# A change to a kernel

A Trainium2 kernel in Tile for eight cores. Each change is traced through the code before it is run; then its result is given, and at the end why.

## The inputs

From the reference program:

~~~python
kernel_name = 'mk_prb_d1_jaxref_r4_e89807'
_drawn_inputs = setup_float32
def setup_float32(seed: int=0):
    np.random.seed(seed)
    _w = jnp.asarray
    def _L0_attn_setup():
        import jax, jax.numpy as jnp
        import numpy as np
        B, T, D, H, R = (1, 1024, 256, 16, 64)
        HD = D // H
        STD = 0.02
        def _low_rank_proj(x, a, b):
            mid = jnp.einsum('btd,hdr->bhtr', x, a)
            return jnp.einsum('bhtr,hrd->bhtd', mid, b)
        key = jax.random.key(0)
        ks = jax.random.split(key, 8)
        return {'hidden_states': jax.random.normal(ks[0], (B, T, D), jnp.float32), 'q_a': STD * jax.random.normal(ks[1], (H, D, R), jnp.float32), 'q_b': STD * jax.random.normal(ks[2], (H, R, HD), jnp.float32), 'k_a': STD * jax.random.normal(ks[3], (H, D, R), jnp.float32), 'k_b': STD * jax.random.normal(ks[4], (H, R, HD), jnp.float32), 'v_w': STD * jax.random.normal(ks[5], (D, D), jnp.float32), 'v_b': jnp.zeros((D,), jnp.float32), 'o_w': STD * jax.random.normal(ks[6], (D, D), jnp.float32), 'o_b': jnp.zeros((D,), jnp.float32)}
    _L0_attn_in = _L0_attn_setup()
    def _L0_ffn_setup():
        import jax, jax.numpy as jnp
        import numpy as np
        N_EXPERT_CAPACITY = 2
        key = jax.random.key(0)
        k1, k2, k3, k4 = jax.random.split(key, 4)
        B, S, D, E, F = (8, 256, 256, 8, 512)
        x = jax.random.normal(k1, (B, S, D), dtype=jnp.float32)
        choice_w = jax.random.uniform(k2, (E, D), dtype=jnp.float32, minval=-1.0, maxval=1.0) * (1.0 / np.sqrt(D))
        w1 = jax.random.uniform(k3, (E, D, F), dtype=jnp.float32, minval=-1.0, maxval=1.0) * (1.0 / np.sqrt(D))
        w2 = jax.random.uniform(k4, (E, F, D), dtype=jnp.float32, minval=-1.0, maxval=1.0) * (1.0 / np.sqrt(F))
        return {'x': x, 'choice_w': choice_w, 'w1': w1, 'w2': w2}
    _L0_ffn_in = _L0_ffn_setup()
    _d = {'L0_attn_hidden_states': _L0_attn_in['hidden_states'], 'L0_attn_q_a': _L0_attn_in['q_a'], 'L0_attn_q_b': _L0_attn_in['q_b'], 'L0_attn_k_a': _L0_attn_in['k_a'], 'L0_attn_k_b': _L0_attn_in['k_b'], 'L0_attn_v_w': _L0_attn_in['v_w'], 'L0_attn_v_b': _L0_attn_in['v_b'], 'L0_attn_o_w': _L0_attn_in['o_w'], 'L0_attn_o_b': _L0_attn_in['o_b'], 'L0_ffn_choice_w': _L0_ffn_in['choice_w'], 'L0_ffn_w1': _L0_ffn_in['w1'], 'L0_ffn_w2': _L0_ffn_in['w2']}
    _x0 = _d['L0_attn_hidden_states']
    _d['L0_attn_hidden_states'] = jax.random.normal(jax.random.fold_in(jax.random.key(0), 1), (16, 512, 256), dtype=_x0.dtype)
    del _x0
    return _d
def setup_float32(seed=0):
    import zlib
    import numpy as np
    out = dict(_drawn_inputs(seed))
    spreads = {'L0_attn_v_b': (0.0, 0.292), 'L0_attn_o_b': (0.0, 0.1)}
    factors = {'L0_attn_q_a': 8.0,
     'L0_attn_q_b': 8.0,
     'L0_attn_k_a': 8.0,
     'L0_attn_k_b': 8.0,
     'L0_attn_v_w': 4.8}
    for name, (base, spread) in spreads.items():
        noise = np.random.default_rng([zlib.crc32(name.encode()), seed]).standard_normal(out[name].shape)
        drawn = base * np.exp(spread * noise) if base else spread * noise
        out[name] = jnp.asarray(drawn.astype(out[name].dtype))
    for name, factor in factors.items():
        out[name] = (out[name] * factor).astype(out[name].dtype)
    return out
def setup_inputs():
    return {k: jnp.asarray(v).astype(jnp.bfloat16) for k, v in setup_float32(0).items()}
~~~

## The kernel

This version passes the check below.

~~~python
from concourse.libnrt import PhysicalAddress
from concourse.replica_groups import get_dma_mask_from_physical, logical_to_physical_core_id
from contextlib import ExitStack
from itertools import chain
import concourse.bass as bass
import concourse.tile as tile
from concourse import mybir
from concourse.masks import make_identity
F32 = mybir.dt.float32
BF = mybir.dt.bfloat16
I32 = mybir.dt.int32
U16 = mybir.dt.uint16
ACT = mybir.ActivationFunctionType
ALU = mybir.AluOpType
AX = mybir.AxisListType
CORES = ("core_a", "core_b", "hbm")
SHIFT = 26.0
def input_shard_spec():
    return {"L0_attn_hidden_states": (CORES, None, None)}
def kernel(tc, ins, outs):
    nc = tc.nc
    V, A, G, PE, SY = nc.vector, nc.scalar, nc.gpsimd, nc.tensor, nc.sync
    x = ins["L0_attn_hidden_states"]
    out = outs[0]
    NB = 2
    with (
        tc.sbuf_pool(name="cst", bufs=1) as cst,
        tc.sbuf_pool(name="wrk", bufs=2) as wrk,
        tc.sbuf_pool(name="ptp", bufs=12) as ptp,
        tc.psum_pool(name="psc", bufs=2) as psc,
        tc.psum_pool(name="psm", bufs=2) as psm,
        tc.psum_pool(name="psy", bufs=1) as psy,
        tc.tile_pool(name="drm", bufs=1, space=bass.MemoryType.DRAM) as drm,
    ):
        def sb(shape, dt, name):
            return cst.tile(shape, dt, name=name)
        early_cm = tc.sbuf_pool(name="early", bufs=1)
        early = early_cm.__enter__()
        def eb(shape, dt, name):
            return early.tile(shape, dt, name=name)
        def mps(shape, dt, name="mps"):
            return psm.tile(shape, dt, name=name, tag="mps")
        epst = sb([128, 1], F32, "epst")
        V.memset(epst[:], 1e-5)
        warm = sb([128, 1], F32, "warm")
        A.activation(warm[:], epst[:], ACT.Sqrt)
        x_sb = sb([128, 8, 256], BF, "x_sb")
        aT = {(nm, g): eb([128, 1, 1024], BF, f"aT{nm}{g}") for nm in "kq" for g in range(2)}
        def load_aT(nm, g):
            src = ins[f"L0_attn_{nm}_a"][:, :, :].flatten().rearrange("(m c) -> m c", c=128)
            SY.dma_start_transpose(out=aT[nm, g][:], in_=src[1024 * g : 1024 * g + 1024, :])
        qb = eb([128, 16, 2, 16], BF, "qb")
        kb = eb([128, 16, 2, 16], BF, "kb")
        G.memset(kb[:], 0.0)
        G.memset(qb[:], 0.0)
        vw = eb([128, 2, 256], BF, "vw")
        owT = sb([128, 2, 256], BF, "owT")
        cw = eb([8, 256], BF, "cw")
        vb = sb([128, 2], BF, "vb")
        ob = sb([128, 256], BF, "ob")
        w1 = sb([128, 8, 2, 512], BF, "w1")
        w2 = sb([128, 8, 4, 256], BF, "w2")
        xv = x[:, :, :].rearrange("b (t p) d -> p (b t) d", p=128)
        SY.dma_start(out=x_sb[:, 0:4], in_=xv[:, 0:4])
        for nm, t_ in (("k", kb), ("q", qb)):
            src = ins[f"L0_attn_{nm}_b"][:, :, :].rearrange("h r e -> r h e")
            for hh in range(2):
                A.dma_start(out=t_[64 * hh : 64 * hh + 64, :, hh], in_=src)
            load_aT(nm, 0)
        SY.dma_start(out=x_sb[:, 4:8], in_=xv[:, 4:8])
        A.dma_start(out=cw[:], in_=ins["L0_ffn_choice_w"][:, :])
        SY.dma_start(out=vw[:], in_=ins["L0_attn_v_w"][:, :].rearrange("(a p) i -> p a i", p=128))
        xT = eb([128, 2, 1024], BF, "xT")
        for b in range(NB):
            SY.dma_start_transpose(out=xT[:, :, 512 * b : 512 * b + 512], in_=x[b])
        load_aT("k", 1)
        load_aT("q", 1)
        SY.dma_start_transpose(out=owT[:], in_=ins["L0_attn_o_w"][:, :])
        with nc.allow_non_contiguous_dma(reason="512-byte bias vector"):
            A.dma_start(out=vb[:], in_=ins["L0_attn_v_b"][:].rearrange("(a p) -> p a", p=128))
        SY.dma_start(out=ob[:], in_=ins["L0_attn_o_b"][:].partition_broadcast(128))
        for e in range(8):
            SY.dma_start(out=w1[:, e], in_=ins["L0_ffn_w1"][e].rearrange("(p h) f -> p h f", h=2))
        SY.dma_start(out=w2[:, 0:4], in_=ins["L0_ffn_w2"][0:4].rearrange("e (a p) d -> p e a d", p=128))
        SY.dma_start(out=w2[:, 4:8], in_=ins["L0_ffn_w2"][4:8].rearrange("e (a p) d -> p e a d", p=128))
        ip_i = sb([128, 1], I32, "ip_i")
        G.iota(ip_i[:], pattern=[[0, 1]], base=0, channel_multiplier=1)
        f_i = eb([128, 32], I32, "f_i")
        G.iota(f_i[:], pattern=[[1, 32]], base=0, channel_multiplier=0)
        wz = eb([128, 512], BF, "wz")
        V.memset(wz[:], 0.0)
        ident = sb([128, 128], BF, "ident")
        make_identity(nc, ident[:])
        tmp_i = sb([128, 1], I32, "tmp_i")
        maskO = sb([128, 1], F32, "maskO")
        maskE = sb([128, 1], F32, "maskE")
        tmp_i3 = sb([128, 1], I32, "tmp_i3")
        head4 = sb([128, 1], F32, "head4")
        mask4 = sb([128, 4], F32, "mask4")
        shb = sb([128, 1], F32, "shb")
        G.memset(shb[:], -SHIFT)
        vpad = sb([128, NB * 4, 16, 32], BF, "vpad")
        identf = sb([128, 128], F32, "identf")
        make_identity(nc, identf[:])
        ones = sb([128, 128], BF, "ones")
        G.memset(ones[:], 1.0)
        se_i = eb([128, 8], I32, "se_i")
        G.iota(se_i[:], pattern=[[-16, 8]], base=0, channel_multiplier=1)
        sel = sb([128, 2, 8], BF, "sel")
        G.memset(sel[:], 0.0)
        iota_p = sb([128, 1], F32, "iota_p")
        tmp_i2 = sb([128, 1], I32, "tmp_i2")
        c1 = sb([128, 1], F32, "c1")
        same8 = eb([128, 32], F32, "same8")
        bd_i = eb([128, 128], I32, "bd_i")
        G.iota(bd_i[:], pattern=[[1, 128]], base=128, channel_multiplier=-1)
        rep16 = sb([128, 128], BF, "rep16")
        cc_i = eb([128, 8], I32, "cc_i")
        G.iota(cc_i[:], pattern=[[1, 8]], base=0, channel_multiplier=0)
        s4 = eb([128, 2], I32, "s4")
        s4f = eb([128, 2], F32, "s4f")
        maskc = sb([128, 8], F32, "maskc")
        gt = sb([128, 8, 8, 2], BF, "gt")
        tk_i = eb([128, 4], I32, "tk_i")
        G.iota(tk_i[:], pattern=[[128, 4]], base=-256, channel_multiplier=1)
        q8 = eb([128, 1], I32, "q8")
        q8f = eb([128, 1], F32, "q8f")
        st = sb([128, 8, 6], F32, "st")
        mv = sb([128, 8, 2], F32, "mv")
        rstd = sb([128, 8], F32, "rstd")
        xn = sb([128, 8, 256], BF, "xn")
        va = sb([128, 8], F32, "va")
        si = sb([128, 8], I32, "si")
        sq = sb([128, 8], F32, "sq")
        def stats(i):
            V.bn_stats(st[:, i], x_sb[:, i])
            V.bn_aggr(mv[:, i], st[:, i])
        def newton(b):
            bs = slice(4 * b, 4 * b + 4)
            V.tensor_scalar(va[:, bs], mv[:, bs, 1], 1e-5, None, ALU.add)
            yield
            V.tensor_scalar(si[:, bs], va[:, bs].bitcast(I32), 1, None, ALU.logical_shift_right)
            yield
            V.tensor_scalar(rstd[:, bs].bitcast(I32), si[:, bs], -1.0, float(0x5F3759DF), ALU.mult, ALU.add)
            yield
            for _ in range(3):
                V.tensor_tensor(sq[:, bs], rstd[:, bs], rstd[:, bs], ALU.mult)
                yield
                V.scalar_tensor_tensor(sq[:, bs], sq[:, bs], -0.5, va[:, bs], ALU.mult, ALU.mult)
                yield
                V.scalar_tensor_tensor(rstd[:, bs], sq[:, bs], 1.5, rstd[:, bs], ALU.add, ALU.mult)
                yield
        def dsl(ap2, H):
            return ap2.rearrange("p (m h) -> p h m", h=2)[:, H]
        xnT = sb([128, 2, 1024], BF, "xnT")
        def xpose(src, dst, b, e0, e1):
            tp = mps([128, 2, 512], BF)
            for i in range(4):
                for H in range(2):
                    PE.transpose(tp[:, H, 128 * i : 128 * i + 128], dsl(src[:, b * 4 + i], H), ident[:])
            sl = slice(512 * b, 512 * b + 512)
            if e0 is e1 is A:
                A.copy(dst[:, :, sl], tp[:])
            else:
                for H, e in enumerate((e0, e1)):
                    if e is A:
                        A.copy(dst[:, H, sl], tp[:, H])
                    else:
                        V.tensor_copy(dst[:, H, sl], tp[:, H])
        WT = {}
        def w_fold(nm, g, tag, eng):
            b_ = kb if nm == "k" else qb
            wp = psy.tile([128, 8, 2, 16], F32, name="wp", tag=tag) if tag else mps([128, 8, 2, 16], F32)
            for h in range(8):
                PE.matmul(
                    wp[:, h],
                    lhsT=aT[nm, g][:, 0, 128 * h : 128 * h + 128],
                    rhs=b_[:, 8 * g + h],
                    start=True, stop=True,
                )
            w_ = sb([128, 2, 8, 16], BF, f"W{nm}{g}")
            src = wp[:].rearrange("p h a e -> p a h e")
            if eng is A:
                A.copy(w_[:], src)
            else:
                V.tensor_copy(w_[:], src)
            for H in range(2):
                WT[nm, g, H] = w_[:, H].rearrange("p h e -> p (h e)")
        qT = sb([128, 2, 1024], BF, "qT")
        kM = sb([128, 4, 2, 1024], BF, "kM")
        MORD = (0, 2, 1, 3)
        def proj_qk(b, g, qeng=None, between=lambda: None):
            for nm in ("k", "q"):
                pp = mps([128, 512], F32)
                for H in range(2):
                    PE.matmul(pp[:], lhsT=WT[nm, g, H], rhs=xnT[:, H, 512 * b : 512 * b + 512], start=(H == 0), stop=(H == 1))
                sl = slice(512 * b, 512 * b + 512)
                if nm == "q":
                    if qeng is A:
                        A.copy(qT[:, g, sl], pp[:])
                    else:
                        V.tensor_copy(qT[:, g, sl], pp[:])
                else:
                    kt = wrk.tile([128, 512], BF, name="kt")
                    A.copy(kt[:], pp[:])
                    between()
                    for m in MORD:
                        V.tensor_scalar(kM[:, m, g, sl], kt[:], mask4[:, m : m + 1], None, ALU.mult)
        vT = sb([128, 2, 256], BF, "vT")
        def lps(shape, dt):
            return psy.tile(shape, dt, name="lps", tag="L")
        cwT = sb([128, 2, 8], BF, "cwT")
        sew = sb([128, 8], F32, "sew")
        order = tc.manual_schedule(
            engines={mybir.EngineType.PE, mybir.EngineType.Activation, mybir.EngineType.DVE, mybir.EngineType.Pool}
        )
        order.__enter__()
        V.tensor_scalar(tmp_i[:], ip_i[:], 16, None, ALU.bitwise_and)
        V.tensor_scalar(tmp_i3[:], ip_i[:], 4, 3, ALU.logical_shift_right, ALU.bitwise_and)
        V.tensor_scalar(tmp_i2[:], ip_i[:], 7, None, ALU.bitwise_and)
        V.tensor_scalar(q8[:], ip_i[:], 31, 3, ALU.bitwise_and, ALU.logical_shift_right)
        V.tensor_scalar(f_i[:], f_i[:], 3, None, ALU.logical_shift_right)
        V.tensor_scalar(maskO[:], tmp_i[:], 16.0, None, ALU.is_equal)
        V.tensor_scalar(maskE[:], tmp_i[:], 0.0, None, ALU.is_equal)
        V.tensor_copy(head4[:], tmp_i3[:])
        V.tensor_scalar(c1[:], tmp_i2[:], 1.0, None, ALU.add)
        V.tensor_copy(q8f[:], q8[:])
        for m in range(4):
            V.tensor_scalar(mask4[:, m : m + 1], head4[:], float(m), None, ALU.is_equal)
        V.tensor_scalar(same8[:], f_i[:], q8f[:], None, ALU.is_equal)
        dm = psc.tile([128, 2, 512], F32, name="dm", tag="sc")
        def warmup(n):
            for i in range(n):
                PE.matmul(dm[:, i % 2], lhsT=wz[:, 0:128], rhs=wz[:], start=True, stop=True, skip_group_check=True)
        warmup(10)
        for i in range(4):
            stats(i)
        A.activation(sq[:, 0:4], mv[:, 0:4, 1], ACT.Sqrt, bias=epst[:])
        V.tensor_scalar(iota_p[:], ip_i[:], 1.0, None, ALU.add)
        for par in range(2):
            V.tensor_scalar(sel[:, par, par::2], se_i[:, par::2], 16.0 - 32.0 * par, None, ALU.is_equal)
        V.tensor_scalar(bd_i[:], bd_i[:], 15, None, ALU.bitwise_and)
        V.tensor_scalar(s4[:, 0:1], ip_i[:], 4, None, ALU.logical_shift_right)
        V.tensor_scalar(rep16[:], bd_i[:], 0.0, None, ALU.is_equal)
        V.tensor_copy(s4f[:, 0:1], s4[:, 0:1])
        V.tensor_copy(gt[:, :, :, 1].rearrange("p (b t) e -> p b t e", b=2), tk_i[:, None, :, None].to_broadcast([128, 2, 4, 8]))
        V.tensor_scalar(maskc[:], cc_i[:], s4f[:, 0:1], None, ALU.is_equal)
        V.reciprocal(rstd[:, 0:4], sq[:, 0:4])
        A.activation(warm[:], shb[:], ACT.Exp)
        w_fold("k", 0, "Y", A)
        for i in range(4):
            V.tensor_scalar(xn[:, i], x_sb[:, i], mv[:, i, 0:1], rstd[:, i : i + 1], ALU.subtract, ALU.mult)
        warmup(6)
        w_fold("q", 0, "L", A)
        xpose(xn, xnT, 0, A, V)
        proj_qk(0, 0, A, lambda: [stats(i) for i in range(4, 7)])
        order.__exit__(None, None, None)
        def newest(engine):
            return next(i for i in reversed(nc.cur_bb.bb.instructions) if i.engine == engine)
        after = ExitStack()
        for e_ in (mybir.EngineType.DVE, mybir.EngineType.PE):
            after.enter_context(tc.issue_after(newest(e_)))
        order = tc.manual_schedule(engines={mybir.EngineType.Activation, mybir.EngineType.Pool})
        order.__enter__()
        row_i = eb([128, 128, 8], I32, "row_i")
        G.iota(row_i[:], pattern=[[1, 128], [0, 8]], base=1, channel_multiplier=0)
        vp2 = vpad[:].rearrange("p t (h par) w -> p (t h) (par w)", par=2)
        G.memset(vp2[:, :, 16:48], 1.0)
        iotaE = sb([128, 128, 8], BF, "iotaE")
        G.tensor_copy(iotaE[:], row_i[:])
        rl = sb([128, 4, 32], F32, "rl")
        yT = sb([128, 2, NB, 512], BF, "yT")
        pts = {}
        Ls = {}
        us = {}
        late_cm = tc.sbuf_pool(name="late", bufs=1, reuse_waits="tile")
        def lb(shape, dt, name):
            return late.tile(shape, dt, name=name)
        units = [(b, g, qd, kind) for g in range(2) for b in range(NB) for kind in range(5) for qd in range(2)]
        def score(i):
            b, g, qd, kind = units[i]
            u = psc.tile([128, 2, 512], F32, name="u", tag="sc")
            pt = ptp.tile([128, 2, 512], BF, name="pt")
            us[i] = u, pt
            if kind < 2:
                items = [(0, kind, 0)]
            elif kind < 4:
                items = [(0, kind - 2, 1), (384, kind - 2, 3)]
            else:
                items = [(0, 0, 2), (256, 1, 2)]
            for c0, par, j in items:
                n = 512 - 128 * j
                for bank in range(2):
                    r = qd + 2 * bank
                    rows = slice(64 * bank, 64 * bank + 64)
                    PE.matmul(
                        u[:, bank, c0 : c0 + n],
                        lhsT=kM[rows, 2 * qd + par, g, 512 * b + 128 * j : 512 * b + 128 * j + 128],
                        rhs=qT[rows, g, 512 * b + 128 * j : 512 * b + 512],
                        start=True, stop=True, skip_group_check=True,
                    )
                    pts[b, g, r, par, j] = (pt, bank, c0)
        def expo(i):
            u, pt = us.pop(i)
            kind = units[i][3]
            A.activation(pt[:], u[:], ACT.Exp, bias=shb[:], scale=0.25)
            if kind < 2:
                aps = [(pt[:, :, 0:128], [[0, 2], [1, 128]])]
            elif kind < 4:
                aps = [(pt[:, :, 0:128], [[0, 2], [1, 128]]), (pt[:, :, 384:512], [[0, 2], [1, 128]])]
            else:
                blk = pt[:].rearrange("p a (c t) -> p a c t", c=2)[:, :, :, 0:128]
                aps = [(blk, [[0, 2], [0, 2], [1, 128]])]
            for blk, pat in aps:
                G.affine_select(out=blk, in_=blk, pattern=pat, compare_op=ALU.is_ge, fill=0.0, base=0, channel_multiplier=-1)
        def av(b, g):
            Y = {}
            for jps in (((0, 0),), ((0, 1),), ((1, 0), (3, 0)), ((1, 1), (3, 1)), ((2, 0), (2, 1))):
                for j, par in jps:
                    if j == 0:
                        Y[par] = psy.tile([128, 512], F32, name="Y", tag="YL"[par])
                    for r in range(4):
                        pt, bank, c0 = pts[b, g, r, par, j]
                        n = 512 - 128 * j
                        PE.matmul(
                            Y[par][32 * r : 32 * r + 32, 128 * j : 512],
                            lhsT=vpad[:, b * 4 + j, g * 8 + 2 * r + par],
                            rhs=pt[:, bank, c0 : c0 + n],
                            start=(j == 0), stop=(j == 2), skip_group_check=True,
                        )
                yield
            Ya = [wrk.tile([128, 512], BF, name=f"Ya{par}", bufs=3) for par in range(2)]
            A.copy(Ya[0][:], Y[0][:])
            V.tensor_copy(Ya[1][:], Y[1][:])
            yield
            ltp = mps([128, 4, 8], F32)
            for t in range(4):
                for par in range(2):
                    PE.matmul(ltp[:, t], lhsT=Ya[par][:, 128 * t : 128 * t + 128], rhs=sel[:, par], start=(par == 0), stop=(par == 1))
            rr = rl[:, 2 * b + g]
            V.reciprocal(rr, ltp[:].rearrange("p t c -> p (t c)"))
            rlb = wrk.tile([128, 4, 8, 16], BF, name="rlb")
            V.tensor_copy(rlb[:].rearrange("p t c e -> p (t c) e"), rr[:, :, None].to_broadcast([128, 32, 16]))
            yu = wrk.tile([128, 512], BF, name="yu")
            V.tensor_scalar(yu[:], Ya[1][:], maskO[:], None, ALU.mult)
            V.scalar_tensor_tensor(yu[:], Ya[0][:], maskE[:], yu[:], ALU.mult, ALU.add)
            yield
            R = mps([128, 512], F32)
            for t in range(4):
                PE.matmul(R[:, 128 * t : 128 * t + 128], lhsT=rlb[:, t].rearrange("p c e -> p (c e)"), rhs=ident[:], start=True, stop=True)
            V.tensor_tensor(yT[:, g, b], yu[:], R[:], ALU.mult)
            yield
        def g_vT():
            tpv = mps([128, 4, 128], BF)
            for H in range(2):
                for a in range(2):
                    PE.transpose(tpv[:, H * 2 + a], dsl(vw[:, a], H), ident[:])
            yield
            V.tensor_copy(vT[:].rearrange("p h (a o) -> p (h a) o", a=2), tpv[:])
        def g_w(nm):
            w_fold(nm, 1, None, V)
            yield
        def g_proj_v(b):
            for s2 in range(2):
                pp = mps([128, 2, 256], F32)
                for s in range(2):
                    t = b * 4 + s2 * 2 + s
                    for H in range(2):
                        PE.matmul(pp[:, s], lhsT=xnT[:, H, 128 * t : 128 * t + 128], rhs=vT[:, H], start=(H == 0), stop=(H == 1))
                t0 = b * 4 + s2 * 2
                src = pp[:].rearrange("p s (hp par e) -> p (s hp) par e", par=2, e=16)
                dst = vpad[:, t0 : t0 + 2].rearrange("p s (hp par) w -> p (s hp) (par w)", par=2)
                V.tensor_copy(dst.rearrange("p x (c e) -> p x c e", c=4)[:, :, 0::3], src)
                yield
        def g_proj_qk(b, g):
            sl = slice(512 * b, 512 * b + 512)
            for nm in ("k", "q"):
                with tc.high_priority():
                    pp = mps([128, 512], F32)
                    for H in range(2):
                        PE.matmul(pp[:], lhsT=WT[nm, g, H], rhs=xnT[:, H, sl], start=(H == 0), stop=(H == 1))
                yield
                with tc.high_priority():
                    if nm == "q":
                        V.tensor_copy(qT[:, g, sl], pp[:])
                    else:
                        kt = wrk.tile([128, 512], BF, name="kt")
                        A.copy(kt[:], pp[:])
                        for m in MORD:
                            if g == 1 and m in (1, 3):
                                G.tensor_tensor(kM[:, m, g, sl], kt[:], mask4[:, m : m + 1].to_broadcast([128, 512]), ALU.mult)
                            else:
                                V.tensor_scalar(kM[:, m, g, sl], kt[:], mask4[:, m : m + 1], None, ALU.mult)
        def g_xnT1():
            tp = mps([128, 2, 512], BF)
            for i in range(4):
                for H in range(2):
                    PE.transpose(tp[:, H, 128 * i : 128 * i + 128], dsl(xn[:, 4 + i], H), ident[:])
            yield
            V.tensor_copy(xnT[:, :, 512:1024], tp[:])
        lg = eb([128, 8, 8], F32, "lg")
        t1 = eb([128, 8, 8], F32, "t1")
        m8 = sb([128, 8], F32, "m8")
        s8 = sb([128, 8], F32, "s8")
        prob = eb([128, 8, 8], F32, "prob")
        prep = eb([128, 4, 16, 8], F32, "prep")
        VV = eb([128, 512], F32, "VV")
        lo = sb([128, 1], F32, "lo")
        thr = sb([128, 1], F32, "thr")
        base = sb([128, 1], F32, "base")
        cnt = sb([128, 1], F32, "cnt")
        cnt32 = eb([128, 32], F32, "cnt32")
        junk32 = eb([128, 32], F32, "junk32")
        npz = sb([128, 1], F32, "npz")
        junk = eb([128, 512], BF, "junk")
        msk = eb([128, 512], F32, "msk")
        cum = eb([128, 512], F32, "cum")
        zer = eb([128, 512], BF, "zer")
        pos = eb([128, 512], BF, "pos")
        posT = sb([128, 4, 16], BF, "posT")
        posd = drm.tile([128, 512], BF, name="posd")
        def g_router():
            stats(7)
            tpc = lps([128, 2, 8], BF)
            for c in range(2):
                PE.transpose(tpc[:, c], cw[:, 128 * c : 128 * c + 128], ident[0:8, 0:8])
            V.tensor_copy(cwT[:], tpc[:])
            yield
            rp = lps([128, 9, 8], F32)
            for c in range(2):
                PE.matmul(rp[:, 8], lhsT=ones[:], rhs=cwT[:, c], start=(c == 0), stop=(c == 1))
            for i in range(4):
                for c in range(2):
                    PE.matmul(rp[:, i], lhsT=xT[:, c, 128 * i : 128 * i + 128], rhs=cwT[:, c], start=(c == 0), stop=(c == 1))
            n1 = newton(1)
            for _ in range(6):
                next(n1)
            yield
            for i in range(4, 8):
                for c in range(2):
                    PE.matmul(rp[:, i], lhsT=xT[:, c, 128 * i : 128 * i + 128], rhs=cwT[:, c], start=(c == 0), stop=(c == 1))
            next(n1)
            V.tensor_copy(sew[:], rp[:, 8])
            next(n1)
            V.tensor_tensor(t1[:], mv[:, :, 0:1].to_broadcast([128, 8, 8]), sew[:, None, :].to_broadcast([128, 8, 8]), ALU.mult)
            next(n1)
            V.tensor_tensor(lg[:], rp[:, 0:8], t1[:], ALU.subtract)
            for _ in n1:
                pass
            V.tensor_tensor(lg[:], lg[:], rstd[:, :, None].to_broadcast([128, 8, 8]), ALU.mult)
            for i in range(4, 6):
                V.tensor_scalar(xn[:, i], x_sb[:, i], mv[:, i, 0:1], rstd[:, i : i + 1], ALU.subtract, ALU.mult)
            V.tensor_reduce(m8[:], lg[:], AX.X, ALU.max)
            for i in range(6, 8):
                V.tensor_scalar(xn[:, i], x_sb[:, i], mv[:, i, 0:1], rstd[:, i : i + 1], ALU.subtract, ALU.mult)
            V.tensor_tensor(lg[:], lg[:], m8[:, :, None].to_broadcast([128, 8, 8]), ALU.subtract)
            yield
            A.activation(lg[:], lg[:], ACT.Exp)
            yield
            V.tensor_reduce(s8[:], lg[:], AX.X, ALU.add)
            V.reciprocal(s8[:], s8[:])
            V.tensor_tensor(prob[:], lg[:], s8[:, :, None].to_broadcast([128, 8, 8]), ALU.mult)
            pv = prob[:].rearrange("p (b t) e -> p t b e", b=2)
            for t in range(4):
                V.tensor_copy(prep[:, t].rearrange("p (b e) k -> p b e k", b=2), pv[:, t][:, :, :, None].to_broadcast([128, 2, 8, 8]))
            V.tensor_copy(gt[:, :, :, 0], prob[:])
            yield
            vps = lps([128, 512], F32)
            for t in range(4):
                PE.transpose(vps[:, 128 * t : 128 * t + 128], prep[:, t].rearrange("p r k -> p (r k)"), identf[:])
            V.tensor_copy(VV[:], vps[:])
            w = 1.0 / 9.0
            V.memset(lo[:], 0.0)
            V.tensor_scalar(thr[:], c1[:], w, lo[:], ALU.mult, ALU.add)
            yield
            NIT = 8
            for it in range(NIT):
                V.tensor_scalar(junk[:], VV[:], thr[:], None, ALU.is_ge, ALU.add, accum_out=cnt[:])
                yield
                V.transpose(cnt32[:], cnt[:].to_broadcast([128, 32]))
                V.scalar_tensor_tensor(junk32[:], cnt32[:], 127.5, same8[:], ALU.is_ge, ALU.mult, accum_out=npz[:])
                if it < NIT - 1:
                    V.tensor_scalar(base[:], c1[:], w / 9.0, lo[:], ALU.mult, ALU.add)
                    V.scalar_tensor_tensor(thr[:], npz[:], w, base[:], ALU.mult, ALU.add)
                V.scalar_tensor_tensor(lo[:], npz[:], w, lo[:], ALU.mult, ALU.add)
                w = w / 9.0
                yield
            V.tensor_scalar(msk[:], VV[:], lo[:], None, ALU.is_ge)
            V.tensor_tensor_scan(cum[:], msk[:], zer[:], 0.0, ALU.add, ALU.add)
            V.tensor_tensor(pos[:], cum[:], msk[:], ALU.mult)
            SY.dma_start(out=posd[:], in_=pos[:])
            yield
            ptps = mps([128, 4, 128], BF)
            for t in range(4):
                PE.transpose(ptps[:, t], pos[:, 128 * t : 128 * t + 128], ident[:])
            V.tensor_copy(posT[:], ptps[:].rearrange("p t (r k) -> p t r k", k=8)[:, :, :, 0])
            yield
        gsb = sb([128, 16], F32, "gsb")
        hTs = {}
        ohT = sb([128, 16, 512], BF, "ohT")
        def g_dispatch(b):
            oh = wrk.tile([128, 4, 128, 8], BF, name="oh", bufs=1)
            for t in range(4):
                V.tensor_tensor(oh[:, t], iotaE[:], posT[:, t, None, b * 8 : b * 8 + 8].to_broadcast([128, 128, 8]), ALU.is_equal)
                if t % 2:
                    yield
            gp = mps([128, 8, 2], F32)
            for e in range(8):
                for t in range(4):
                    PE.matmul(gp[:, e], lhsT=oh[:, t, :, e], rhs=gt[:, b * 4 + t, e], start=(t == 0), stop=(t == 3))
                if e == 3:
                    yield
            V.tensor_copy(gsb[:, b * 8 : b * 8 + 8], gp[:, :, 0])
            tc8 = wrk.tile([128, 8, 8], BF, name="tc8")
            V.tensor_tensor(tc8[:], gp[:, :, 1:2].to_broadcast([128, 8, 8]), maskc[:, None, :].to_broadcast([128, 8, 8]), ALU.mult)
            yield
            ip = mps([128, 64], F32)
            PE.matmul(ip[:], lhsT=rep16[:], rhs=tc8[:].rearrange("p e c -> p (e c)"), start=True, stop=True)
            idx = wrk.tile([128, 64], U16, name="idx")
            V.tensor_scalar(idx[:], ip[:], 256.0, 2.0, ALU.add, ALU.mult)
            yield
            for q in range(2):
                G.indirect_copy(
                    xin[:, b, 4 * q : 4 * q + 4].rearrange("p e s h -> p (e s) h"),
                    xnI[:, b],
                    idx[:, 32 * q : 32 * q + 32],
                    True,
                )
            yield
        def g_h(e):
            hT = late.tile([128, 4, 256], BF, name=f"hT{e}")
            hp = psc.tile([128, 4, 256], F32, name="hp", tag="sc")
            for f in range(4):
                for H in range(2):
                    PE.matmul(hp[:, f], lhsT=w1[:, e, H, 128 * f : 128 * f + 128], rhs=xin[:, :, e, :, H], start=(H == 0), stop=(H == 1))
            yield
            A.activation(hT[:], hp[:], ACT.Silu)
            hTs[e] = hT
        bias = sb([128, 256], F32, "bias")
        xb = sb([128, 8, 256], F32, "xb")
        def g_bias():
            vbb = wrk.tile([128, 2, 128], BF, name="vbb", bufs=1)
            V.tensor_copy(vbb[:], vb[:, :, None].to_broadcast([128, 2, 128]))
            yield
            bps = mps([128, 256], F32)
            for gi in range(2):
                PE.matmul(bps[:], lhsT=vbb[:, gi], rhs=owT[:, gi], start=(gi == 0), stop=(gi == 1))
            V.tensor_tensor(bias[:], bps[:], ob[:], ALU.add)
            yield
        def g_ohT():
            def bc(c):
                t_ = wrk.tile([128, 4, 512], BF, name="posbc")
                SY.dma_start(out=t_[:], in_=posd[:].rearrange("(r k) t -> r k t", k=8)[4 * c : 4 * c + 4, 0].partition_broadcast(128))
                return t_
            nxt = [bc(0), bc(1)]
            yield
            for c in range(4):
                cur = nxt.pop(0)
                for i in range(4):
                    V.tensor_scalar(ohT[:, 4 * c + i], cur[:, i], iota_p[:], None, ALU.is_equal)
                    if i == 1:
                        yield
                if c < 2:
                    nxt.append(bc(c + 2))
                yield
        flag = sb([1, 1], I32, "flag")
        okc = sb([128, 1], BF, "okc")
        cmask = sb([128, 896], BF, "cmask")
        G.memset(cmask[:], 0.0)
        G.affine_select(out=cmask[:], in_=cmask[:], pattern=[[-1, 896]], compare_op=ALU.is_ge, fill=-3e38, base=384, channel_multiplier=1)
        def guard():
            rlv = rl[:].rearrange("p a c -> p (a c)")
            ok = wrk.tile([128, 128], BF, name="ok", bufs=1)
            V.tensor_scalar(ok[:], rlv, 1e-32, None, ALU.is_ge)
            V.scalar_tensor_tensor(ok[:], rlv, 1e30, ok[:], ALU.is_le, ALU.mult, accum_out=okc[:])
            fp = psy.tile([1, 1], F32, name="fp", tag="Y")
            PE.matmul(fp[:], lhsT=okc[:], rhs=ones[:, 0:1], start=True, stop=True)
            V.tensor_scalar(flag[:], fp[:], 16384.0, None, ALU.not_equal)
            bad = nc.values_load(flag[:], min_val=0, max_val=1)
            with tc.If(bad != 0):
                vz = wrk.tile([128, 4, 8, 128], BF, name="vz", tag="oh", bufs=1)
                V.memset(vz[:], 0.0)
                hm = wrk.tile([128, 2], F32, name="hm", bufs=1)
                V.tensor_scalar(hm[:, 0:1], iota_p[:], 64.5, None, ALU.is_lt)
                V.tensor_scalar(hm[:, 1:2], iota_p[:], 64.5, None, ALU.is_gt)
                with tc.For_i(0, NB) as b, tc.For_i(0, 2) as g:
                    for c in range(8):
                        V.tensor_copy(
                            vz[:, :, c, 16 * c : 16 * c + 16],
                            vpad[:, bass.ds(4 * b, 4), bass.ds(8 * g + c, 1), 16 * (c % 2) : 16 * (c % 2) + 16].rearrange("p t o e -> p (t o) e"),
                        )
                    with tc.For_i(0, 4) as t:
                        exact(vz, hm, b, g, t)
        def exact(vz, hm, b, g, t):
            Yx = psy.tile([128, 128], F32, name="Yx", tag="Y")
            qh = wrk.tile([128, 2, 128], BF, name="qh", bufs=1)
            for u in range(2):
                V.tensor_scalar(
                    qh[:, u], qT[:, bass.ds(g, 1), bass.ds(512 * b + 128 * t, 128)].rearrange("p o t -> p (o t)"),
                    hm[:, u : u + 1], None, ALU.mult,
                )
            for c in range(8):
                S = psc.tile([128, 512], F32, name="S", tag="sc")
                PE.matmul(
                    S[:],
                    lhsT=qh[:, c // 4],
                    rhs=kM[:, c % 4, bass.ds(g, 1), bass.ds(512 * b, 512)].rearrange("p o t -> p (o t)"),
                    start=True, stop=True,
                )
                V.tensor_tensor(S[:], S[:], cmask[:, bass.ds(384 - 128 * t, 512)], ALU.add)
                mx = wrk.tile([128, 3], F32, name="mx")
                V.tensor_reduce(mx[:, 0:1], S[:], AX.X, ALU.max)
                V.tensor_scalar(mx[:, 0:1], mx[:, 0:1], -0.25, None, ALU.mult)
                P = ptp.tile([128, 512], F32, name="P", tag="pt")
                A.activation(P[:], S[:], ACT.Exp, bias=mx[:, 0:1], scale=0.25, accum_out=mx[:, 1:2])
                V.reciprocal(mx[:, 2:3], mx[:, 1:2])
                Pn = ptp.tile([128, 512], BF, name="Pn", tag="pt")
                V.tensor_scalar(Pn[:], P[:], mx[:, 2:3], None, ALU.mult)
                tp = mps([128, 512], BF)
                for j in range(4):
                    PE.transpose(tp[:, 128 * j : 128 * j + 128], Pn[:, 128 * j : 128 * j + 128], ident[:])
                PT = ptp.tile([128, 512], BF, name="PT", tag="pt")
                V.tensor_copy(PT[:], tp[:])
                for j in range(4):
                    PE.matmul(Yx[:], lhsT=vz[:, j, c], rhs=PT[:, 128 * j : 128 * j + 128], start=(c == 0 and j == 0), stop=(c == 7 and j == 3))
            V.tensor_copy(yT[:, bass.ds(g, 1), bass.ds(b, 1), bass.ds(128 * t, 128)].rearrange("p o u t -> p (o u t)"), Yx[:])
        G.memset(zer[:], 0.0)
        xnI = sb([128, 2, 512, 2], BF, "xnI")
        def steps(gen, at):
            return [gen, list(at)]
        router = g_router()
        its = [10, 11, 13, 14, 16, 17, 19, 20]
        pqk = {10: steps(g_proj_qk(1, 0), [6, 7, 7]), 20: steps(g_proj_qk(0, 1), [13, 15, 16]), 30: steps(g_proj_qk(1, 1), [22, 24, 25])}
        last = steps(av(1, 1), [34, 36, 38, 39])
        plan = [
            steps(g_vT(), [0, 0]),
            steps(router, [0, 1, 2, 6, 7, 9]),
            pqk[10],
            pqk[20],
            pqk[30],
            steps(g_xnT1(), [4, 5]),
            steps(g_proj_v(0), [3, 6]),
            steps(g_proj_v(1), [11, 12]),
            steps(chain(g_w("k"), g_w("q")), [9, 10]),
            steps(av(0, 0), [8, 9, 10, 11, 12, 14, 31, 33]),
            steps(av(1, 0), [15, 16, 17, 19, 21, 22, 35, 37]),
            steps(av(0, 1), [24, 25, 27, 29, 31, 32, 38, 39]),
            last,
            steps(g_bias(), [34, 36]),
            steps(router, [u for u in its for _ in range(2)] + [21, 27]),
            steps(g_dispatch(0), [28, 28, 29, 30, 31, 32]),
            steps(g_dispatch(1), [30, 30, 32, 33, 34, 35]),
        ]
        with tc.high_priority():
            score(0)
        for i in range(40):
            if i + 1 in pqk:
                for _ in pqk[i + 1][0]:
                    pass
            with tc.high_priority():
                if i + 1 < 40:
                    score(i + 1)
                expo(i)
            if i in (8, 10):
                b = i // 2 - 4
                G.tensor_copy(xnI[:, b], xnT[:, :, 512 * b : 512 * b + 512].rearrange("p h t -> p t h"))
            for gen, at in plan:
                for _ in range(at.count(i)):
                    with tc.issue_after(newest(mybir.EngineType.PE)) if i > 25 else ExitStack():
                        next(gen, None)
            if i == 27:
                for _ in router:
                    pass
                early_cm.__exit__(None, None, None)
                late = late_cm.__enter__()
                xin = lb([128, 2, 8, 128, 2], BF, "xin")
        for gen, _ in plan:
            if gen is not last[0]:
                for _ in gen:
                    pass
        for i in range(8):
            G.tensor_tensor(xb[:, i], x_sb[:, i], bias[:], ALU.add)
        hs = chain(*[g_h(e) for e in range(8)])
        next(hs)
        for _ in last[0]:
            next(hs, None)
        for _ in hs:
            pass
        order.__exit__(None, None, None)
        after.close()
        for _ in g_ohT():
            pass
        guard()
        every = [w1[:, 2 * i : 2 * i + 2].rearrange("p e h f -> p (e h f)").rearrange("p (r d) -> p r d", r=8) for i in range(4)]
        every += [t_.rearrange("p g t -> p (g t)").rearrange("p (r d) -> p r d", r=8) for t_ in (qT[:], kM[:, 0], kM[:, 1], kM[:, 2])]
        mine = [lb([128, 256], BF, f"mine{i}") for i in range(8)]
        y = lb([128, 8, 2, 256], BF, "y")
        outv = out[:, :, :].rearrange("(r b) (t p) d -> b t p r d", b=2, p=128)
        with tc.collective(replica_groups=[list(range(8))], shared_outs=[w1[:], qT[:], kM[:]], sems=8) as cc:
            for b in range(NB):
                for eh in range(2):
                    yp = psc.tile([128, 4, 256], F32, name="yp", tag="sc")
                    for e4 in range(4):
                        e = eh * 4 + e4
                        for f in range(4):
                            PE.matmul(yp[:, e4], lhsT=hTs[e][:, f, 128 * b : 128 * b + 128], rhs=w2[:, e, f], start=(f == 0), stop=(f == 3))
                    for e4 in range(4):
                        e = eh * 4 + e4
                        g_ = gsb[:, b * 8 + e : b * 8 + e + 1]
                        A.activation(y[:, e, b], yp[:, e4], ACT.Copy, scale=g_)
                for t in range(4):
                    i = b * 4 + t
                    op = mps([128, 256], F32)
                    for g in range(2):
                        PE.matmul(op[:], lhsT=yT[:, g, b, 128 * t : 128 * t + 128], rhs=owT[:, g], start=(g == 0), stop=False)
                    for e in range(8):
                        PE.matmul(op[:], lhsT=ohT[:, b * 8 + e, 128 * t : 128 * t + 128], rhs=y[:, e, b], start=False, stop=(e == 7))
                    V.tensor_tensor(mine[i][:], op[:], xb[:, i], ALU.add)
            for arm in tc.SwitchCoreId([mybir.EngineType.Pool, mybir.EngineType.SP], n=128):
                rank = arm.logical % 8
                node = arm.pa.node_id
                root = PhysicalAddress.from_phys(logical_to_physical_core_id(arm.logical - rank, node), node_id=node)
                for i in range(8):
                    cc.remote_dma(
                        every[i][:, rank], mine[i][:], remote_sem=cc.sems[i], pid=root.pnc, routing_id=root.rid,
                        dma_engine_mask=get_dma_mask_from_physical(int(arm), root.phys),
                    )
                if rank == 0:
                    for i in range(8):
                        n = 0
                        for r in range(8):
                            src = logical_to_physical_core_id(arm.logical + r, node)
                            n += get_dma_mask_from_physical(src, root.phys).bit_count()
                        cc.wait_inc(cc.sems[i], n, acquire=[every[i]])
                        SY.dma_start(out=outv[i // 4, i % 4], in_=every[i])
        late_cm.__exit__(None, None, None)
~~~

## The check

Each version is built for the chip and then run in the instruction-level simulator with its race detector on. The run must end, and the outputs must be finite and agree with the reference within bounds. A version can fail by a data race, a semaphore race, a deadlock, NaN or inf, wrong values, a read of memory that it has not written, or a refusal by the build. The simulator fills memory that was never written with NaN and refuses most reads of bytes that still belong to an earlier tile. Tile gives a tile its slot at its first write; tiles of one tag take their slots in the order in which the code first writes them, while other ready work may be reordered; a deadlock over slots is found when the kernel is built. The race detector takes semaphore waits and drains, with what follows from them, as order. Queue order serves between TensorE's matmuls and transposes, except in the row-tile case below; on another engine it does not order a compute instruction's write after an earlier compute instruction's read, whatever the distance. It also counts as data races, when nothing orders them, two engines on one PSUM bank and 32-partition quadrant, reads included; two matmuls from different row tiles of one tiling mode into one bank and quadrant; and two Pool instructions in which different Q7 cores both read or both write the same 16 partitions, the cores being counted from each operand's start partition. A wait on an engine's compute instruction covers its earlier compute instructions. Most reads of SBUF or PSUM bytes last written under another tensor's name are refused, padding included.

## Change 1, to the kernel above

~~~diff
--- before.py
+++ after.py
@@ -43,7 +43,7 @@
         epst = sb([128, 1], F32, "epst")
         V.memset(epst[:], 1e-5)
         warm = sb([128, 1], F32, "warm")
-        A.activation(warm[:], epst[:], ACT.Sqrt)
+        A.activation(warm[:], epst[:], ACT.Exp)
         x_sb = sb([128, 8, 256], BF, "x_sb")
         aT = {(nm, g): eb([128, 1, 1024], BF, f"aT{nm}{g}") for nm in "kq" for g in range(2)}
         def load_aT(nm, g):
@@ -129,27 +129,9 @@
         mv = sb([128, 8, 2], F32, "mv")
         rstd = sb([128, 8], F32, "rstd")
         xn = sb([128, 8, 256], BF, "xn")
-        va = sb([128, 8], F32, "va")
-        si = sb([128, 8], I32, "si")
-        sq = sb([128, 8], F32, "sq")
         def stats(i):
             V.bn_stats(st[:, i], x_sb[:, i])
             V.bn_aggr(mv[:, i], st[:, i])
-        def newton(b):
-            bs = slice(4 * b, 4 * b + 4)
-            V.tensor_scalar(va[:, bs], mv[:, bs, 1], 1e-5, None, ALU.add)
-            yield
-            V.tensor_scalar(si[:, bs], va[:, bs].bitcast(I32), 1, None, ALU.logical_shift_right)
-            yield
-            V.tensor_scalar(rstd[:, bs].bitcast(I32), si[:, bs], -1.0, float(0x5F3759DF), ALU.mult, ALU.add)
-            yield
-            for _ in range(3):
-                V.tensor_tensor(sq[:, bs], rstd[:, bs], rstd[:, bs], ALU.mult)
-                yield
-                V.scalar_tensor_tensor(sq[:, bs], sq[:, bs], -0.5, va[:, bs], ALU.mult, ALU.mult)
-                yield
-                V.scalar_tensor_tensor(rstd[:, bs], sq[:, bs], 1.5, rstd[:, bs], ALU.add, ALU.mult)
-                yield
         def dsl(ap2, H):
             return ap2.rearrange("p (m h) -> p h m", h=2)[:, H]
         xnT = sb([128, 2, 1024], BF, "xnT")
@@ -235,7 +217,7 @@
         warmup(10)
         for i in range(4):
             stats(i)
-        A.activation(sq[:, 0:4], mv[:, 0:4, 1], ACT.Sqrt, bias=epst[:])
+        G.tensor_scalar(rstd[:, 0:4], mv[:, 0:4, 1], 1e-5, -0.5, ALU.add, ALU.pow)
         V.tensor_scalar(iota_p[:], ip_i[:], 1.0, None, ALU.add)
         for par in range(2):
             V.tensor_scalar(sel[:, par, par::2], se_i[:, par::2], 16.0 - 32.0 * par, None, ALU.is_equal)
@@ -245,8 +227,6 @@
         V.tensor_copy(s4f[:, 0:1], s4[:, 0:1])
         V.tensor_copy(gt[:, :, :, 1].rearrange("p (b t) e -> p b t e", b=2), tk_i[:, None, :, None].to_broadcast([128, 2, 4, 8]))
         V.tensor_scalar(maskc[:], cc_i[:], s4f[:, 0:1], None, ALU.is_equal)
-        V.reciprocal(rstd[:, 0:4], sq[:, 0:4])
-        A.activation(warm[:], shb[:], ACT.Exp)
         w_fold("k", 0, "Y", A)
         for i in range(4):
             V.tensor_scalar(xn[:, i], x_sb[:, i], mv[:, i, 0:1], rstd[:, i : i + 1], ALU.subtract, ALU.mult)
@@ -432,21 +412,14 @@
             for i in range(4):
                 for c in range(2):
                     PE.matmul(rp[:, i], lhsT=xT[:, c, 128 * i : 128 * i + 128], rhs=cwT[:, c], start=(c == 0), stop=(c == 1))
-            n1 = newton(1)
-            for _ in range(6):
-                next(n1)
+            G.tensor_scalar(rstd[:, 4:8], mv[:, 4:8, 1], 1e-5, -0.5, ALU.add, ALU.pow)
             yield
             for i in range(4, 8):
                 for c in range(2):
                     PE.matmul(rp[:, i], lhsT=xT[:, c, 128 * i : 128 * i + 128], rhs=cwT[:, c], start=(c == 0), stop=(c == 1))
-            next(n1)
             V.tensor_copy(sew[:], rp[:, 8])
-            next(n1)
             V.tensor_tensor(t1[:], mv[:, :, 0:1].to_broadcast([128, 8, 8]), sew[:, None, :].to_broadcast([128, 8, 8]), ALU.mult)
-            next(n1)
             V.tensor_tensor(lg[:], rp[:, 0:8], t1[:], ALU.subtract)
-            for _ in n1:
-                pass
             V.tensor_tensor(lg[:], lg[:], rstd[:, :, None].to_broadcast([128, 8, 8]), ALU.mult)
             for i in range(4, 6):
                 V.tensor_scalar(xn[:, i], x_sb[:, i], mv[:, i, 0:1], rstd[:, i : i + 1], ALU.subtract, ALU.mult)
~~~

### Trace

1. Hunks in order.
 - (a) `warm` is now filled with `ACT.Exp` of `epst` instead of `ACT.Sqrt`.
 - (b) The tiles `va`, `si`, `sq` in pool `cst` and the generator `newton` go.
 - (c) `A.activation(sq[:, 0:4], ...)` becomes `G.tensor_scalar(rstd[:, 0:4], mv[:, 0:4, 1], 1e-5, -0.5, ALU.add, ALU.pow)` inside the four-engine manual schedule.
 - (d) `V.reciprocal(rstd[:, 0:4], sq[:, 0:4])` and the second write of `warm` go.
 - (e) In `g_router`, `newton(1)` and its `next(n1)` calls go, and a Pool `tensor_scalar` writes `rstd[:, 4:8]`.
 No PSUM bank, pool tag or explicit semaphore is touched.

2. Leftover names. Does anything still read `va`, `si` or `sq`? Their uses were inside `newton`, the removed Sqrt and the removed reciprocal. `n1` had four sites in `g_router`, all deleted. `epst` is still written by `V.memset(epst[:], 1e-5)` before the Exp reads it. `warm` has no reader at all. Nothing dangles.

3. The arithmetic. The old first half was sqrt(var + 1e-5), then its reciprocal. The new form is (var + 1e-5) raised to -0.5, the same quantity. The old second half started from a bit trick and took three Newton steps towards the same quantity. For var near 1 both give about 1. The base of the power is at least 1e-5, since a variance is non-negative, so no NaN from a negative base and no infinity. Operator order: op0 is `add` with 1e-5, op1 is `pow` with -0.5, so the tensor is the base and the scalar the exponent.

4. Could the routing change? `lg` is scaled by `rstd`, and softmax probabilities then feed a threshold search. `NIT = 8` rounds divide the interval by 9 each, to about 1/43 million, so very close probabilities are all that a last-place change in `rstd` could reorder. Both old forms approximated the same number (the ScalarE square root itself was some tens of ULP off), and a direct power in fp32 lies no farther from it. No systematic shift arises; a reordering would need a near-tie at the capacity edge.

5. Legality on Pool. Inputs: `mv` is [128, 8, 2] F32 in SBUF; `mv[:, 0:4, 1]` is [128, 4] with a step of two elements. Output `rstd[:, 0:4]` is [128, 4] F32 in SBUF. Neither is in PSUM, which the Trainium skill says GpSimd cannot reach. Both start at partition 0 and cover 128 partitions, step one row in dim 0, and are 4-byte aligned (`mv[:, 4:8, 1]` starts at element 9, byte 36). The scalars are immediates. Whether `pow` is accepted on this engine the Trainium skill does not say. GpSimd runs its operations as software on Q7 cores, so a transcendental ALU operation has no stage limit there; this remains the one unprinted point.

6. Who writes `mv` before the first new read? `stats(i)` for i = 0..3 runs on DVE just above, each with `V.bn_aggr(mv[:, i], st[:, i])`. The Pool read spans columns 0..3, all written, under the name `mv`. It is a cross-engine read after write, and Tile derives its semaphore from the tile access. The next write of `mv` is `stats(4)` in `proj_qk`'s `between`, to columns 4..6, disjoint from what Pool read.

7. Formerly reciprocal and reader shared DVE, and the reciprocal waited on ScalarE. Now the reader itself must wait on Pool. The removed reciprocal took its wait on ACT with it, but that wait guarded only `sq`, which is gone. The pointer scalar access is traced like any read, so the new edge Pool to DVE exists.

8. Second half. Router step 0 (at i = 0) issues `stats(7)`; step 1 (at i = 1) issues the Pool power. Columns 4, 5, 6 were written by `between` in `proj_qk(0, 0, ...)`, column 7 by step 0. Readers come in step 2: `V.tensor_tensor(lg[:], lg[:], rstd[...])` over all eight columns, then `xn` for 4..7. Every column has a writer before it. The `yield` count of `g_router` is unchanged, because `next(n1)` consumed `newton`'s yields only, so `[0, 1, 2, 6, 7, 9]` still lines up.

9. Does the Pool order make a cycle? In the first manual block Pool now holds one instruction, waiting on DVE's `stats(3)`. DVE before that point needs `ip_i`, `f_i`: iotas traced earlier on Pool. Could the power sit ahead of such an iota in Pool's queue? It becomes ready only once `stats(3)` has been placed, which in DVE's fixed order follows `tmp_i` and `same8`, which need those iotas placed. `se_i`, `bd_i`, `cc_i`, `tk_i` are needed only after the stats, and do not depend on the power. No loop.

10. Second Pool order. At i = 1 the power follows `expo(1)`'s `affine_select` and precedes `expo(2)`'s. It waits on `stats(7)`, which needs `x_sb[:, 4:8]`, loaded by `SY.dma_start`, and no PSUM slot. `stats(7)` waits on nothing that Pool issues later. Pool is delayed, never blocked for good.

11. Pool against Pool: are there Q7 partition conflicts? Both new instructions start at partition 0 with 128 partitions, so core k stays on 16k..16k+15, as do the full-height iotas and `affine_select`s beside them. No other Pool instruction touches `rstd` or `mv`.

12. ScalarE. With Sqrt gone, the first table is Exp, and copies are in every set. The loads are placed at compile time, so the missing second `warm` cannot leave a wrong table. `newest` looks only for DVE and PE instructions, and those still exist at that point.

13. Weighing. Space shrinks, and every new read has an earlier traced writer of the same name. The riskiest new access is Pool's write of `rstd` read by DVE, closed by Tile's dependency on that tile. The residual risk is a builder refusal of `pow` on Pool, then a near-tie in routing. The forecast is that the version should pass.

Verdict before the run: it passes the check (chance of passing: 88 in 100).

### Result

The version was refused by the build.

~~~text
AssertionError: tensor_scalar on nc.gpsimd: op0=add and op1=pow must each be one of bypass, add, subtract, mult, max, min, is_equal, is_gt, is_ge, is_le, is_lt, the Pool engine's TENSOR_SCALAR op set (neuron-cc: NCC_IXCG966 "Instruction engine check failed (Pool)"; a bit-vector op pair is a Vector-engine-only form there, NCC_IBIR766). not_equal and the bit-vector ops run on nc.vector.tensor_scalar; divide, pow, mod and abs_max on neither engine's tensor_scalar
~~~

## Trying a fix

The message refuses a `tensor_scalar` on `nc.gpsimd` with op0=add and op1=pow: `pow` is outside the Pool set, and it names `pow` as available on neither engine's `tensor_scalar`. The build stops at the change's `G.tensor_scalar(rstd[:, 0:4], ..., ALU.add, ALU.pow)`; the router's line for `rstd[:, 4:8]` carries the same pair. Step 5 left this point open and argued past it. Moving the line to `V` would not help. A repair that keeps the change's aim must supply the inverse square root from accepted operations, without the Sqrt table. The old bit-trick seed needs a shift, which the message leaves to the Vector engine. The Newton steps need only `mult` and `add`, so they can stay on Pool, for both halves.

~~~diff
--- before.py
+++ after.py
@@ -130,4 +130,17 @@
         rstd = sb([128, 8], F32, "rstd")
         xn = sb([128, 8, 256], BF, "xn")
+        va = sb([128, 8], F32, "va")
+        si = sb([128, 8], I32, "si")
+        sq = sb([128, 8], F32, "sq")
+        def rsqrt(b):
+            bs = slice(4 * b, 4 * b + 4)
+            V.tensor_scalar(va[:, bs], mv[:, bs, 1], 1e-5, None, ALU.add)
+            V.tensor_scalar(si[:, bs], va[:, bs].bitcast(I32), 1, None, ALU.logical_shift_right)
+            V.tensor_scalar(rstd[:, bs].bitcast(I32), si[:, bs], -1.0, float(0x5F3759DF), ALU.mult, ALU.add)
+            for _ in range(3):
+                G.tensor_tensor(sq[:, bs], rstd[:, bs], rstd[:, bs], ALU.mult)
+                G.tensor_tensor(sq[:, bs], sq[:, bs], va[:, bs], ALU.mult)
+                G.tensor_scalar(sq[:, bs], sq[:, bs], -0.5, 1.5, ALU.mult, ALU.add)
+                G.tensor_tensor(rstd[:, bs], rstd[:, bs], sq[:, bs], ALU.mult)
         def stats(i):
             V.bn_stats(st[:, i], x_sb[:, i])
@@ -218,5 +231,5 @@
         for i in range(4):
             stats(i)
-        G.tensor_scalar(rstd[:, 0:4], mv[:, 0:4, 1], 1e-5, -0.5, ALU.add, ALU.pow)
+        rsqrt(0)
         V.tensor_scalar(iota_p[:], ip_i[:], 1.0, None, ALU.add)
         for par in range(2):
@@ -413,5 +426,5 @@
                 for c in range(2):
                     PE.matmul(rp[:, i], lhsT=xT[:, c, 128 * i : 128 * i + 128], rhs=cwT[:, c], start=(c == 0), stop=(c == 1))
-            G.tensor_scalar(rstd[:, 4:8], mv[:, 4:8, 1], 1e-5, -0.5, ALU.add, ALU.pow)
+            rsqrt(1)
             yield
             for i in range(4, 8):
~~~

No `pow` remains, and every Pool operation is `mult` or `add`. The three seed instructions are those the passing kernel ran on DVE, and the three restored tiles fit where they stood before. Each half adds twelve Pool instructions, all from partition 0, which wait only on earlier DVE work; later readers of `rstd` wait on Pool. The remaining risk is rounding near a routing tie or a cycle through the two manual orders; neither looks likely. Chance of passing: 88 in 100.

The patched version passed the check.

The run confirms the cure: no `pow` is left and the values pass; the patched version was not run on a chip. The patch gives up the single Pool instruction and the removal of the seed and its tiles: each half costs three DVE and twelve Pool instructions. "wait only on earlier DVE work" is false: later Newton steps also need earlier Pool results. The passing kernel ran the seed for columns 4:8 only.

## Why change 1 failed

The rule that decides is the message's: each operation of a Pool `tensor_scalar` must itself be in the accepted set, so the legal `add` does not carry its partner. No timing, memory or value enters. Before the change every `tensor_scalar` stood on `V` and none used `ALU.pow`; the root came from ScalarE's Sqrt with a reciprocal, or from `newton`.

On a chip. The build refuses this version, so no program exists and nothing reaches a chip.

The trace in hindsight. Step 5 went wrong. It put the right question to `ALU.add, ALU.pow` on Pool, and then argued that Q7 software means "a transcendental ALU operation has no stage limit there". Flexible cores do not imply that a given opcode accepts every ALU operation. Step 13 did name the refusal as the residual risk, but ranked it under a pass.

The kernel gave a hint, though no proof: every `tensor_scalar` in it is on `V`, and Pool's two-input arithmetic uses `G.tensor_tensor`, as in the `kM` masks and `xb`. Both new lines thus bring an instruction and operation pair that no line of the kernel vouches for. The operation list itself is printed only in the message, so knowing the rule was needed.

Step 2 miscounted: `n1` stood on six lines of `g_router`, not at four sites (its creation, the `next(n1)` in the loop, three single `next(n1)` calls and the closing `for _ in n1:`). The diff deletes all six, so its conclusion that nothing dangles holds. Step 9's count of one Pool instruction in the first manual block is right for the failing version; the patched version has twelve there.

To carry over. When a change moves arithmetic to another engine, or gives an instruction a new ALU operation, check each operation against the set that this instruction accepts on that engine; here `pow` is refused in `tensor_scalar` on Pool and on the Vector engine alike, while Pool's accepts `mult` and `add`.
